# A change to a kernel

A Trainium2 kernel in raw Bass. Each change is traced through the code before it is run; then its result is given, and at the end why.

## The inputs

The reference program's inputs, by name, type and shape:

~~~text
x: float32 [8, 128, 256]
ctx_1024: float32 [8, 128, 128]
fside_BxSx2_0: float32 [8, 128, 2]
mask_BxS2_bf1: bool [8, 128]
g_xattn: float32 [4]
g_ffn: float32 [4]
L0_xattn_Wq: float32 [256, 2048]
L0_xattn_Wk: float32 [128, 2048]
L0_xattn_Wv: float32 [128, 2048]
L0_xattn_Wo: float32 [2048, 256]
L0_xattn_gq: float32 [128]
L0_xattn_gk: float32 [128]
L0_ffn_gate_W_packed: int32 [2048, 128]
L0_ffn_gate_scales: float32 [2048, 8]
L0_ffn_up_W_packed: int32 [2048, 128]
L0_ffn_up_scales: float32 [2048, 8]
L0_ffn_down_W_packed: int32 [256, 1024]
L0_ffn_down_scales: float32 [256, 64]
L1_xattn_Wq: float32 [256, 256]
L1_xattn_bq: float32 [256]
L1_xattn_Wk: float32 [128, 256]
L1_xattn_bk: float32 [256]
L1_xattn_Wv: float32 [128, 256]
L1_xattn_bv: float32 [256]
L1_xattn_Wkv_dca: float32 [128, 512]
L1_xattn_bkv_dca: float32 [512]
L1_xattn_qn_w: float32 [16]
L1_xattn_qn_b: float32 [16]
L1_xattn_kn_w: float32 [16]
L1_xattn_kn_b: float32 [16]
L1_xattn_kn_dca_w: float32 [16]
L1_xattn_kn_dca_b: float32 [16]
L1_xattn_Wo: float32 [256, 256]
L1_xattn_bo: float32 [256]
L1_ffn_input2: float32 [256, 256]
L1_ffn_scale: float32 []
L1_ffn_scale1: float32 []
L2_xattn_Wq: float32 [256, 2048]
L2_xattn_Wk: float32 [128, 1024]
L2_xattn_Wv: float32 [128, 1024]
L2_xattn_Wo: float32 [2048, 256]
L2_ffn_wq_gate: int32 [704, 256]
L2_ffn_s_gate: float32 [704]
L2_ffn_wq_up: int32 [704, 256]
L2_ffn_s_up: float32 [704]
L2_ffn_wq_down: int32 [256, 704]
L2_ffn_s_down: float32 [256]
L3_xattn_Wq: float32 [256, 256]
L3_xattn_Wkv: float32 [128, 512]
L3_xattn_Wout: float32 [256, 256]
L3_xattn_bout: float32 [256]
L3_ffn_gate_w: float32 [16, 256]
L3_ffn_w1: float32 [16, 256, 176]
L3_ffn_w2: float32 [16, 176, 256]
L3_ffn_sw1: float32 [1, 256, 176]
L3_ffn_sw2: float32 [1, 176, 256]
~~~

## The kernel

This version passes the check below. Parts that the changes do not touch are left out, as marked.

~~~python
from contextlib import ExitStack
import concourse.bass as bass
from concourse import mybir
F32 = mybir.dt.float32
BF16 = mybir.dt.bfloat16
I32 = mybir.dt.int32
U32 = mybir.dt.uint32
U8 = mybir.dt.uint8
ALU = mybir.AluOpType
ACT = mybir.ActivationFunctionType
AX = mybir.AxisListType.X
P = 128
B = 8
CB = 4
CT = CB * P
D = 256
STAGES = 16
WIDE, FFN, NARROW, FP8 = "wide", "ffn", "narrow", "fp8"
KIND = [WIDE, FFN, NARROW, FP8, WIDE, FFN, NARROW, FFN]
HEADS = 16
MOE_H = 176
EXPERTS = 16
MOE_ALL = (EXPERTS + 1) * MOE_H
HID2 = 704
NEG = 1e30
RSQRT_SEED = float(0x5F3759DF)
def tile_sizes(total):
    return [min(P, total - i) for i in range(0, total, P)]
TILES = {1: tile_sizes(2048), 5: tile_sizes(HID2), 7: tile_sizes(MOE_ALL)}
FFN_BASE = {n: sum(len(TILES[m // 2]) for m in range(n) if m // 2 in TILES) for n in range(STAGES)}
DOWN_BASE = {n: FFN_BASE[n] - sum(m // 2 in TILES for m in range(n)) for n in range(STAGES)}
class Narrow:
    def __init__(self, s):
        self.s = s
        self.hd = 16 if s == 2 else 8
        self.heads = P // self.hd
        self.keys = 112 if s == 2 else 128
        self.scale = float(self.hd) ** -0.5
        self.groups = self.heads // 4
        order = [(f, g) for f in range(2) for g in range(self.groups)]
        self.order = order + [("dca", 0)] * (s == 2)
        self.n = len(self.order)
        self.batch_base = 0 if s == 2 else B
        self.group_base = 0 if s == 2 else 5 * B
        mid, late = CB * self.n // 2, CB * self.n + 3 * self.n
        self.turn_steps = {mid: (1, 0), mid + 2: (1, 1), late: (2, 0), late + 2: (2, 1)}
    def steps(self):
        for t in range(B):
            for k, (f, g) in enumerate(self.order):
                yield t, f, g, k, self.group_base + t * self.n + k
GATE_LEAD = {1: 0, 5: 0, 7: 8}
DOWN_LAG = 2
def build(nc, dram, out):
    with ExitStack() as ctx:
        def sb(name, shape, dt=F32):
            return ctx.enter_context(nc.sbuf_tensor(name, shape, dt))
        sems = {}
        def sem(name):
            sems[name] = ctx.enter_context(nc.semaphore(name))
            return sems[name]
        bank = [ctx.enter_context(nc.psum_tensor(f"bank{i}", [P, 512], F32)) for i in range(8)]
        consts = sb("consts", [P, 552])
        ident = consts[:, 0:128]
# ... lines 64 to 91 left out
        row_sum = sb("row_sum", [P, HEADS, CB])
        k_ss = sb("k_ss", [P, HEADS, CB])
        any_valid = sb("any_valid", [P, B])
        n_max = sb("n_max", [P, 4, 16])
        n_sum = sb("n_sum", [P, 4, 16])
        score = sb("score", [P, CB, 16])
        route = sb("route", [P, 8, CB * 16])
        A = sb("A", [P, 10240])
        Bw = sb("Bw", [P, 12288])
        H = sb("H", [P, 8192])
        S = sb("S", [P, 5120])
        R = sb("R", [P, 4608])
        X = sb("X", [P, 1024])
        def ring(region, off, n, cols=512):
            return [region[:, off + i * cols:off + (i + 1) * cols] for i in range(n)]
        def split(ap, pattern, **kw):
            return ap.rearrange(pattern, **kw)
        q_ring, q2_ring, p_ring, pt_ring = ring(S, 0, 2), ring(S, 1024, 2), ring(S, 2048, 4), ring(S, 4096, 2)
# ... lines 110 to 151 left out
        ln_w, ln_b = R[:, 1280:1312], R[:, 1312:1344]
        dca_lnw, dca_lnb = R[:, 1344:1360], R[:, 1360:1376]
        out_bias = {2: R[:, 1376:1632], 6: R[:, 1280:1536]}
        q_tok, q_tmp, dca_diff = S[:, 0:256], S[:, 512:768], S[:, 1024:1280]
        nqT = ring(X, 0, 2, 256)
        n_out = X[:, 512:768]
        kbd = [H[:, 2048 * f:2048 * (f + 1)] for f in range(2)]
        vpad = [H[:, 4096 + 2048 * f:4096 + 2048 * (f + 1)] for f in range(2)]
# ... lines 160 to 172 left out
        ln_done, xT_mm, xT_cp = sem("ln_done"), sem("xT_mm"), sem("xT_cp")
        y_ready, resid_done, stored = sem("y_ready"), sem("resid_done"), sem("stored")
# ... lines 175 to 192 left out
        NAR = {s: Narrow(s) for s in (2, 6)}
        def turn_bank(n, f):
            if n == 0 or KIND[(n - 1) // 2] in (WIDE, FP8):
                return f
            if KIND[(n - 1) // 2] == NARROW:
                return 0
            return 4 + f
        DCA_V_STEPS = [3, 4, 6, 7, 9, 10, 12, 13]
        WIDE_INDEX = {0: 0, 1: 1, 8: 2, 9: 3}
# ... lines 202 to 204 left out
            def load(dst, src, what):
                sp.dma_start(dst, src).then_inc(ld[what], 16)
# ... lines 207 to 269 left out
        def _(pe):
            def transpose_x(n, f):
                c = n % 2
                pe.wait_ge(ln_done, n + 1)
                for b in range(CB):
                    src = xn[:, c, b, f::2] if n // 2 == 1 else xn[:, c, b, f * P:(f + 1) * P]
                    mm = nc.tensor.transpose(bank[turn_bank(n, f)][:, b * P:(b + 1) * P], src, ident)
                mm.then_inc(xT_mm, 1)
            def keys0(a, b):
                for g in range(4):
                    u = 4 * b + g
                    if u >= 2:
                        pe.wait_ge(k_cp, 16 * a + u - 1)
                    nc.tensor.matmul(bank[2 + u % 2][:, :], ctxT[:, CB * a + b, :], L0_wk[:, 512 * g:512 * g + 512],
                                     start=True, stop=True).then_inc(k_mm, 1)
# ... lines 285 to 525 left out
            def narrow(n):
# ... lines 527 to 529 left out
                def project(t):
                    bt = na.batch_base + t
                    if bt:
                        pe.wait_ge(n_tok, bt)
                    if t == CB:
                        pe.wait_ge(xT_cp, 2 * n + 4)
                    for f in range(2):
                        mm = nc.tensor.matmul(bank[1][:, 0:256], xT[:, t // CB, f, (t % CB) * P:(t % CB + 1) * P],
                                              nq[s][:, f, :], start=(f == 0), stop=(f == 1))
                    mm.then_inc(n_q, 1)
                def turn(t):
                    bt = na.batch_base + t
                    pe.wait_ge(n_tok, bt + 1)
                    if bt:
                        pe.wait_ge(n_qT, bt)
                    for f in range(2):
                        mm = nc.tensor.transpose(bank[2][:, f * P:(f + 1) * P], q_tok[:, f * P:(f + 1) * P], ident)
                    mm.then_inc(n_tr, 1)
                def finish(t):
                    pe.wait_ge(n_otc, na.batch_base + t + 1)
                    for f in range(2):
                        mm = nc.tensor.matmul(bank[6 + t // 2 % 2][:, (t % 2) * D:(t % 2 + 1) * D],
                                              n_out[:, f * P:(f + 1) * P], nout[s][:, f, :],
                                              start=(f == 0), stop=(f == 1))
                    if t % 2:
                        mm.then_inc(y_ready, 1)
                steps = list(na.steps())
                project(0)
                turn(0)
                for i in range(len(steps) + 5):
                    if i < len(steps):
                        t, f, g, k, gi = steps[i]
                        bt = na.batch_base + t
# ... lines 563 to 575 left out
                        mm.then_inc(n_s, 1)
                        if k == 0 and t + 1 < B:
                            project(t + 1)
                        if k == na.n // 2 and t + 1 < B:
                            turn(t + 1)
                    if i in na.turn_steps:
                        m, f = na.turn_steps[i]
                        if (m, f) != (1, 0):
                            pe.wait_ge(xT_cp, 2 * (n + m) + f)
                        transpose_x(n + m, f)
                    if i >= 5 and steps[i - 5][3] == na.n - 1:
                        finish(steps[i - 5][0])
                    j = i - 3
                    if 0 <= j < len(steps):
                        t, f, g, k, gi = steps[j]
                        pe.wait_ge(n_pn, gi + 1)
                        if gi:
                            pe.wait_ge(n_ptc_a if gi % 2 == 0 else n_ptc_v, (gi + 1) // 2)
                        for u in range(2 if f == "dca" else 4):
                            w = P if f == "dca" else na.keys
                            mm = nc.tensor.transpose(bank[5][0:w, u * P:(u + 1) * P],
                                                     p_ring[gi % 4][:, u * w:(u + 1) * w], ident)
                        mm.then_inc(n_ptm, 1)
                    j = i - 4
                    if 0 <= j < len(steps):
                        t, f, g, k, gi = steps[j]
                        bt = na.batch_base + t
                        dst = bank[7 - t // 2 % 2]
                        pe.wait_ge(n_ptc_a if gi % 2 else n_ptc_v, gi // 2 + 1)
                        if k == 0:
                            if bt:
                                pe.wait_ge(n_otc, bt)
                            if t % 2 == 0:
                                pe.wait_ge(resid_done, 2 * n + t // 2)
                        if f == "dca":
                            for ff in range(2):
                                mm = nc.tensor.matmul(dst[:, ff * P:(ff + 1) * P],
                                                      vdca[:, t, ff * P:(ff + 1) * P],
                                                      pt_ring[gi % 2][:, ff * P:(ff + 1) * P],
                                                      start=False, stop=True, skip_group_check=True)
                        else:
                            pe.wait_ge(n_vpad, 2 * bt + f + 1)
                            for u in range(4):
                                h = 4 * g + u
                                mm = nc.tensor.matmul(dst[:, f * P:(f + 1) * P],
                                                      vpad[f][0:na.keys, h * P:(h + 1) * P],
                                                      pt_ring[gi % 2][0:na.keys, u * P:(u + 1) * P],
                                                      start=(k == 0 and u == 0), stop=(h == na.heads - 1),
                                                      skip_group_check=True)
                        mm.then_inc(n_otm, 1)
# ... lines 626 to 643 left out
        def _(act):
            def copy_xT(n, f):
                act.wait_ge(xT_mm, 2 * n + f + 1)
                dst = xqT[:, f, :] if n // 2 == 3 else xT[:, n % 2, f, :]
                nc.scalar.activation(dst, bank[turn_bank(n, f)][:, :], ACT.Copy).then_inc(xT_cp, 1)
# ... lines 649 to 660 left out
            def keys0(a, b):
                for g in range(4):
                    u = 4 * b + g
                    act.wait_ge(k_mm, 16 * a + u + 1)
                    if u >= 2:
                        act.wait_ge(k_red, 16 * a + u - 1)
                    src = bank[2 + u % 2][:, :]
                    nc.scalar.activation(q2_ring[u % 2], src, ACT.Square).then_inc(k_sq, 1)
                    nc.scalar.activation(heads[:, 4 * g:4 * g + 4, b * P:(b + 1) * P],
                                         src.rearrange("p (h d) -> p h d", h=4), ACT.Copy).then_inc(k_cp, 1)
# ... lines 671 to 755 left out
            def narrow(n):
                s = n // 2
                na = NAR[s]
                def copy_qT(t):
                    bt = na.batch_base + t
                    act.wait_ge(n_tr, bt + 1)
                    nc.scalar.activation(nqT[bt % 2], bank[2][:, 0:256], ACT.Copy).then_inc(n_qT, 1)
                steps = list(na.steps())
                copy_qT(0)
                for i in range(len(steps) + 5):
                    if i < len(steps):
                        t, f, g, k, gi = steps[i]
                        act.wait_ge(n_nb, gi + 1)
                        if gi >= 4:
                            act.wait_ge(n_ptm, gi - 3)
                        if f == "dca":
                            nc.scalar.activation(p_ring[gi % 4][:, 0:256], dca_diff, ACT.Exp,
                                                 scale=na.scale).then_inc(n_ex, 1)
                        else:
                            for u in range(4):
                                cols = slice(u * na.keys, (u + 1) * na.keys)
                                e = nc.scalar.activation(p_ring[gi % 4][:, cols], bank[3 + gi % 2][:, cols], ACT.Exp,
                                                         bias=n_max[:, gi % 4, u:u + 1], scale=na.scale,
                                                         accum_out=n_sum[:, gi % 4, u:u + 1])
                            e.then_inc(n_ex, 1)
                        if k == na.n // 2 and t + 1 < B:
                            copy_qT(t + 1)
                    if i in na.turn_steps:
                        m, f = na.turn_steps[i]
                        copy_xT(n + m, f)
                    j = i - 3
                    if 0 <= j < len(steps) and steps[j][4] % 2:
                        t, f, g, k, gi = steps[j]
                        act.wait_ge(n_ptm, gi + 1)
                        if gi >= 2:
                            act.wait_ge(n_otm, gi - 1)
                        w, m = (P, 256) if f == "dca" else (na.keys, 512)
                        nc.scalar.activation(pt_ring[gi % 2][0:w, 0:m], bank[5][0:w, 0:m], ACT.Copy)\
                            .then_inc(n_ptc_a, 1)
                    j = i - 4
                    if 0 <= j < len(steps) and steps[j][3] == na.n - 1:
                        t, f, g, k, gi = steps[j]
                        act.wait_ge(n_otm, gi + 1)
                        nc.scalar.activation(n_out, bank[7 - t // 2 % 2][:, 0:256], ACT.Copy).then_inc(n_otc, 1)
            act.wait_ge(ld["rows"], 128)
            nc.scalar.activation(tg[:, :], gates[:, :], ACT.Tanh).then_inc(tg_ready, 1)
            act.wait_ge(trig_arg, 1)
            nc.scalar.activation(trig[:, 4:6, :], trig[:, 2:4, :], ACT.Sin).then_inc(trig_sin, 1)
            act.wait_ge(ctxT_mm, 1)
            for i in range(2):
                m = nc.scalar.activation(ctxT[:, 4 * i:4 * i + 4, :].rearrange("p b k -> p (b k)"), bank[4 + i][:, :],
# ... lines 807 to 820 left out
        def _(pool):
            def broadcast(ap, shape):
                return ap.unsqueeze(2).broadcast_to(shape)
            def selection():
                rows = sel.rearrange("p (e j) -> p e j", e=EXPERTS + 1)
                nc.gpsimd.memset(sel, 0.0).then_inc(sel_chain, 1)
                for k in range(3):
                    pool.wait_ge(sel_chain, k + 1)
                    nc.gpsimd.affine_select(out=rows, in_=rows, compare_op=ALU.not_equal, fill=1.0,
                                            base=-(EXPERTS + 1) * k, pattern=[[-1, EXPERTS + 1], [0, MOE_H]],
                                            channel_multiplier=1).then_inc(sel_chain, 1)
# ... lines 832 to 846 left out
            def narrow(n):
                s = n // 2
                na = NAR[s]
                def pad_v(t, f):
                    bt = na.batch_base + t
                    if t == 0:
                        pool.wait_ge(c_v, na.batch_base + B)
                    else:
                        pool.wait_ge(n_otm, na.group_base + (t - 1) * na.n + (f + 1) * na.groups)
                    dst = bass.AP(vpad[f].tensor, vpad[f].offset,
                                  [list(vpad[f].ap[0]), [P + na.hd, na.heads], [1, na.hd]])
                    nc.gpsimd.tensor_copy(
                        dst, v_all[:, t, f * P:(f + 1) * P].rearrange("p (h d) -> p h d", d=na.hd))\
                        .then_inc(n_vpad, 1)
                def spread_k(t):
                    if t == 0:
                        pool.wait_ge(c_kT, na.batch_base + B)
                    else:
                        pool.wait_ge(n_s, na.group_base + (t - 1) * na.n + 2 * na.groups)
                    shape = [P, na.heads, na.keys]
                    nc.gpsimd.tensor_tensor(
                        kbd[1][:, 0:na.heads * na.keys].rearrange("p (h k) -> p h k", h=na.heads),
                        kT_all[:, t, 1, 0:na.keys].unsqueeze(1).broadcast_to(shape),
                        head_mask[s].unsqueeze(2).broadcast_to(shape), ALU.mult).then_inc(n_kbd_g, 1)
# ... lines 871 to 877 left out
                for i, (t, f, g, k, gi) in enumerate(steps):
                    pool.wait_ge(n_rs, gi + 1)
                    m, w = (16, 16) if f == "dca" else (4, na.keys)
                    v = p_ring[gi % 4][:, 0:m * w].rearrange("p (h k) -> p h k", h=m)
                    nc.gpsimd.tensor_tensor(v, v, broadcast(n_sum[:, gi % 4, 0:m], [P, m, w]), ALU.mult)\
                        .then_inc(n_pn, 1)
                    if t and k == 2 * na.groups + 3 - na.n:
                        pad_v(t, 1)
                    if k == na.n - 1 and t + 1 < B:
                        spread_k(t + 1)
                        pad_v(t + 1, 0)
            for n in range(STAGES):
                if n in (2, 10):
                    pool.wait_ge(y_ready, 2 * n)
# ... lines 892 to 906 left out
        def _(dve):
            count = [0]
            def link(ins):
                count[0] += 1
                ins.then_inc(v_chain, 1)
                dve.wait_ge(v_chain, count[0])
            def mark(ins):
                count[0] += 1
                ins.then_inc(v_chain, 1)
                return count[0]
            def tt(o, a, b, op):
                return nc.vector.tensor_tensor(o, a, b, op)
            def ts(o, a, s1, s2, op0, op1=ALU.bypass):
                return nc.vector.tensor_scalar(o, a, s1, s2, op0, op1) if s2 is not None else \
                    nc.vector.tensor_scalar(o, a, s1, None, op0)
            def stt(o, a, s, b, op0, op1):
                return nc.vector.scalar_tensor_tensor(o, a, s, b, op0, op1)
            def rsqrt(dst, v, scale, eps, width, ss_index=0):
                x, y, t = (newton[:, k, 0:width] for k in range(3))
                if ss_index:
                    ts(x, v, scale, eps, ALU.mult, ALU.add).then_inc(ss_read, 1)
                    dve.wait_ge(ss_read, ss_index)
                else:
                    link(ts(x, v, scale, eps, ALU.mult, ALU.add))
                link(ts(t.bitcast(I32), x.bitcast(I32), 1, None, ALU.logical_shift_right))
                link(ts(y.bitcast(I32), t.bitcast(I32), -1.0, RSQRT_SEED, ALU.mult, ALU.add))
                for k in range(3):
                    link(tt(t, y, y, ALU.mult))
                    link(stt(t, t, -0.5, x, ALU.mult, ALU.mult))
                    if k < 2:
                        link(stt(y, t, 1.5, y, ALU.add, ALU.mult))
                return stt(dst, t, 1.5, y, ALU.add, ALU.mult)
            def quantise(v, t, u, scale):
                link(ts(v, v, scale, None, ALU.mult))
                link(ts(t.bitcast(U32), v.bitcast(U32), 0x7F800000, None, ALU.bitwise_and))
                link(ts(t, t, 2.0 ** -6, 1.5 * 2.0 ** 20, ALU.max, ALU.mult))
                link(tt(u, v, t, ALU.add))
                link(tt(v, u, t, ALU.subtract))
                link(ts(t, v, 1.1 * 2.0 ** 119, None, ALU.mult))
                return stt(v, t, 0.0, v, ALU.mult, ALU.add)
            def moments(n):
                c = n % 2
                for b in range(CB):
                    m = mark(nc.vector.bn_stats(stats[:, b, :], x_sb[:, CB * c + b, :]))
                dve.wait_ge(v_chain, m)
                for b in range(CB):
                    m = mark(nc.vector.bn_aggr(mv[:, b, :], stats[:, b, :]))
                dve.wait_ge(v_chain, m)
                link(rsqrt(x_rstd[:, :], mv[:, :, 1], 1.0, 1e-5, CB))
# ... lines 956 to 969 left out
            def layer_norm(n):
                moments(n)
                normalise(n)
            def residual(n, j):
                s, c = n // 2, n % 2
                dve.wait_ge(y_ready, 2 * n + j + 1)
                x = x_sb[:, CB * c + 2 * j:CB * c + 2 * j + 2, :]
                y = bank[6 + j][:, :].rearrange("p (b d) -> p b d", b=2)
                gate = tg[:, s // 2 + 4 * (s % 2):s // 2 + 4 * (s % 2) + 1]
                if s == 3:
                    gate = scales8[:, 2:3]
                if s == 5:
                    if j:
                        dve.wait_ge(resid_done, 2 * n + 1)
                    t = X[:, 0:512].rearrange("p (b d) -> p b d", b=2)
                    link(tt(t, y, down_scale.unsqueeze(1).broadcast_to([P, 2, D]), ALU.mult))
                    i = stt(x, t, gate, x, ALU.mult, ALU.add)
                elif s in (2, 6):
                    t = X[:, 768:1024]
                    link(ts(t, out_bias[s], gate, None, ALU.mult))
                    link(tt(x, x, t.unsqueeze(1).broadcast_to([P, 2, D]), ALU.add))
                    i = stt(x, y, gate, x, ALU.mult, ALU.add)
                else:
                    i = stt(x, y, gate, x, ALU.mult, ALU.add)
                i.then_inc(resid_done, 1)
# ... lines 995 to 1027 left out
            def keys0(a, b):
                for g in range(4):
                    u = 4 * b + g
                    dve.wait_ge(k_sq, 16 * a + u + 1)
                    nc.vector.tensor_reduce(k_ss[:, 4 * g:4 * g + 4, b],
                                            q2_ring[u % 2].rearrange("p (h d) -> p h d", h=4), AX, ALU.add)\
                        .then_inc(k_red, 1)
            def scale_keys0(a):
                dve.wait_ge(k_red, 16 * a + 16)
                flat = k_ss[:, :, :].rearrange("p h b -> p (h b)")
                rsqrt(flat, flat, 1.0 / P, 1e-5, 64).then_inc(k_rstd, 1)
                dve.wait_ge(k_rstd, a + 1)
                dve.wait_ge(k_cp, 16 * a + 16)
                for h in range(0, HEADS, 2):
                    v = heads[:, h, :].rearrange("p (b d) -> p b d", b=CB)
                    tt(v, v, k_ss[:, h, :].unsqueeze(2).broadcast_to([P, CB, P]), ALU.mult)\
                        .then_inc(k_scaled_v, 1)
# ... lines 1045 to 1102 left out
            def cast_ff2():
                dve.wait_ge(ld["ff2"], 128)
                for k, (lo, hi) in enumerate(((0, 1408), (1408, 2816), (2816, 4352))):
                    v = Bw[:, lo:hi]
                    ts(v, v.bitcast(I32), -128.0, None, ALU.add).then_inc(ff2_cast, 1)
# ... lines 1108 to 1121 left out
                def in_top2(dst, v, tie, size, ra, rb):
                    shape = [P, CB, size, size]
                    other, own = v.unsqueeze(2).broadcast_to(shape), v.unsqueeze(3).broadcast_to(shape)
                    link(tt(ra, other, own, ALU.is_equal))
                    link(tt(ra, ra, tie.unsqueeze(1).broadcast_to(shape), ALU.mult))
                    link(tt(rb, other, own, ALU.is_gt))
                    link(tt(ra, ra, rb, ALU.add))
                    link(nc.vector.tensor_reduce(dst, ra, AX, ALU.add))
                    link(ts(dst, dst, 2.0, None, ALU.is_lt))
# ... lines 1131 to 1195 left out
            def quantise_w8():
                flat = w8_raw.rearrange("p k n -> p (k n)")
                dve.wait_ge(ld["L1"], 80)
                link(quantise(flat, w8_tmp[0], w8_tmp[1], scales8[:, 1:2]))
                nc.vector.tensor_copy(w8[:, :, :], w8_raw).then_inc(w8_ready, 1)
            def norm_k(c, j, part):
# ... lines 1202 to 1213 left out
                       ALU.add).then_inc(c_v, 1)
                    centre(v, k_tmp.rearrange("p (h d) -> p h d", d=16), 16)
                else:
                    rescale(v, v, 16, 1e-6, ln_w[:, 16:32].unsqueeze(1), ln_b[:, 16:32].unsqueeze(1), [P, 16, 16])\
                        .then_inc(c_tok, 1)
                    dve.wait_ge(c_tok, t + 1)
            def rope(dst, tmp, src, b):
                pairs = src.rearrange("p (h q e) -> p h q e", q=4, e=2)
                out_ = tmp.rearrange("p (h q e) -> p h q e", q=4, e=2)
                link(tt(dst.rearrange("p (h q) -> p h q", q=8), src.rearrange("p (h q) -> p h q", q=8),
                        cosx[:, b, :, :].rearrange("p q e -> p (q e)").unsqueeze(1).broadcast_to([P, 32, 8]),
                        ALU.mult))
                for e in range(2):
                    link(tt(out_[:, :, :, e], pairs[:, :, :, 1 - e],
                            sinx[:, b, :, e].unsqueeze(1).broadcast_to([P, 32, 4]), ALU.mult))
                return tt(dst, dst, tmp, ALU.add)
            def rope_k(c, j):
                t = CB * c + j
                dve.wait_ge(c_kv, B + t + 1)
                dve.wait_ge(c_tr, B + t)
                i = rope(k_tok, k_tmp, bank[4][:, 0:256], t)
                i.then_inc(c_tok, 1)
                nc.vector.tensor_copy(v_all[:, t, :], bank[4][:, 256:512]).then_inc(c_v, 1)
                dve.wait_ge(c_tok, B + t + 1)
            def centre(v, t, m):
                width = v.shape[-1]
                mean = newton_wide[:, 0, 0:m]
                link(nc.vector.tensor_reduce(mean, v, AX, ALU.add))
                link(ts(mean, mean, -1.0 / width, None, ALU.mult))
                link(tt(v, v, mean.unsqueeze(2).broadcast_to([P, m, width]), ALU.add))
                link(tt(t, v, v, ALU.mult))
                link(nc.vector.tensor_reduce(mean, t, AX, ALU.add))
            def rescale(v, rows, m, eps, w, b, shape):
                width = v.shape[-1]
                mean, rstd = newton_wide[:, 0, 0:m], newton_wide[:, 1, 0:m]
                link(rsqrt(rstd, mean, 1.0 / width, eps, m))
                link(tt(v, v, rstd.unsqueeze(2).broadcast_to([P, m, width]), ALU.mult))
                link(tt(rows, rows, w.broadcast_to(shape), ALU.mult))
                return tt(rows, rows, b.broadcast_to(shape), ALU.add)
            def dca_k_norm():
                dve.wait_ge(dca_mm, B + 1)
                link(tt(dca_tok, bank[5][:, 0:256], dca_bias[:, 0:256], ALU.add))
                v = dca_tok.rearrange("p (h d) -> p h d", d=16)
                centre(v, dca_tmp.rearrange("p (h d) -> p h d", d=16), 16)
                link(rescale(v, v, 16, 1e-6, dca_lnw.unsqueeze(1), dca_lnb.unsqueeze(1), [P, 16, 16]))
                nc.vector.nop().then_inc(dca_norm, 1)
            def dca_k_spread():
                dve.wait_ge(dca_tr, 1)
                for f in range(2):
                    src = bank[5][:, f * P:(f + 1) * P].rearrange("p (b k) -> p b k", b=B)
                    shape = [P, B, 8, 16]
                    tt(kdca[:, f, :, :, :], src.unsqueeze(2).broadcast_to(shape),
                       head_mask[2].unsqueeze(1).unsqueeze(3).broadcast_to(shape), ALU.mult).then_inc(dca_ready, 1)
            def dca_v(b):
                dve.wait_ge(dca_mm, b + 1)
                link(tt(vdca[:, b, :], bank[5][:, 0:256], dca_bias[:, 256:512], ALU.add))
                v = vdca[:, b, :].rearrange("p (f k) -> p f k", f=2)
                tt(v, v, dca_mask.unsqueeze(1).broadcast_to([P, 2, P]), ALU.mult).then_inc(dca_ready, 1)
            def narrow(n):
                s = n // 2
                na = NAR[s]
                def tokens(t, part):
                    bt = na.batch_base + t
                    if part == 0:
                        dve.wait_ge(n_q, bt + 1)
                        if bt:
                            dve.wait_ge(n_tr, bt)
                    v = q_tok.rearrange("p (h d) -> p h d", d=16)
                    if s == 2 and part == 0:
                        link(tt(q_tok, bank[1][:, 0:256], q_bias, ALU.add))
                        centre(v, q_tmp.rearrange("p (h d) -> p h d", d=16), 16)
                    elif s == 2:
                        rescale(v, v, 16, 1e-6, ln_w[:, 0:16].unsqueeze(1), ln_b[:, 0:16].unsqueeze(1),
                                [P, 16, 16]).then_inc(n_tok, 1)
                        dve.wait_ge(n_tok, bt + 1)
                    elif part == 0:
                        rope(q_tok, q_tmp, bank[1][:, 0:256], t).then_inc(n_tok, 1)
                        dve.wait_ge(n_tok, bt + 1)
                def spread_k(t):
                    if t == 0:
                        dve.wait_ge(c_kT, na.batch_base + B)
                    else:
                        dve.wait_ge(n_s, na.group_base + (t - 1) * na.n + na.groups)
                    shape = [P, na.heads, na.keys]
                    tt(kbd[0][:, 0:na.heads * na.keys].rearrange("p (h k) -> p h k", h=na.heads),
                       kT_all[:, t, 0, 0:na.keys].unsqueeze(1).broadcast_to(shape),
                       head_mask[s].unsqueeze(2).broadcast_to(shape), ALU.mult).then_inc(n_kbd_v, 1)
                steps = list(na.steps())
                if s == 2:
                    dve.wait_ge(w8_ready, 1)
                tokens(0, 0)
                tokens(0, 1)
                spread_k(0)
                for i in range(len(steps) + 6):
                    if i < len(steps):
                        t, f, g, k, gi = steps[i]
                        dve.wait_ge(n_s, gi + 1)
                        m, w = (16, 16) if f == "dca" else (4, na.keys)
                        sc = bank[3 + gi % 2][:, 0:m * w].rearrange("p (h k) -> p h k", h=m)
                        top = n_max[:, gi % 4, 0:m]
                        link(nc.vector.tensor_reduce(top, sc, AX, ALU.max))
                        if f == "dca":
                            tt(dca_diff.rearrange("p (h k) -> p h k", h=16), sc,
                               top.unsqueeze(2).broadcast_to([P, 16, 16]), ALU.subtract).then_inc(n_nb, 1)
                        else:
                            ts(top, top, -na.scale, None, ALU.mult).then_inc(n_nb, 1)
                    j = i - 1
                    if 0 <= j < len(steps):
                        t, f, g, k, gi = steps[j]
                        dve.wait_ge(n_ex, gi + 1)
                        m = 16 if f == "dca" else 4
                        total = n_sum[:, gi % 4, 0:m]
                        if f == "dca":
                            link(nc.vector.tensor_reduce(
                                total, p_ring[gi % 4][:, 0:256].rearrange("p (h k) -> p h k", h=16), AX, ALU.add))
                        nc.vector.reciprocal(total, total).then_inc(n_rs, 1)
                    if i >= 5 and i - 5 < len(steps) and steps[i - 5][3] == na.n - 1 and steps[i - 5][0] % 2:
                        t = steps[i - 5][0]
                        residual(n + t // CB, t // 2 % 2)
                        if t % CB == CB - 1:
                            dve.wait_ge(resid_done, 2 * n + 2 + 2 * (t // CB))
                            layer_norm(n + 2 + t // CB)
                    if i == na.n - 1:
                        layer_norm(n + 1)
                    j = i - 3
                    if 0 <= j < len(steps) and steps[j][4] % 2 == 0:
                        t, f, g, k, gi = steps[j]
                        dve.wait_ge(n_ptm, gi + 1)
                        if gi >= 2:
                            dve.wait_ge(n_otm, gi - 1)
                        w, m = (P, 256) if f == "dca" else (na.keys, 512)
                        nc.vector.tensor_copy(pt_ring[gi % 2][0:w, 0:m], bank[5][0:w, 0:m]).then_inc(n_ptc_v, 1)
                    if i < len(steps):
                        t, f, g, k, gi = steps[i]
                        if t + 1 < B:
                            if k <= 1:
                                tokens(t + 1, k)
                            if k == na.n // 2:
                                spread_k(t + 1)
# ... lines 1353 to 1355 left out
            layer_norm(0)
            dve.wait_ge(ld["rows"], 128)
            ts(gqk[:, 2:3], gqk[:, 0:1], gqk[:, 1:2], float(P) ** -0.5, ALU.mult, ALU.mult).then_inc(gqk_set, 1)
            ang, turns, args = trig[:, 0, :], trig[:, 1, :], trig[:, 2:4, :]
# ... lines 1360 to 1420 left out
def kernel(**inputs):
# ... lines 1422 to 1426 left out
    def by_rows(w, p=128):
        return w.reshape(-1, p, w.shape[-1]).transpose(1, 0, 2).reshape(p, -1)
    def by_pairs(w):
        return np.concatenate([w[:, 0::2], w[:, 1::2]], 1)
    def pad_rows(w, rows):
        return np.concatenate([w, np.zeros((rows - w.shape[0],) + w.shape[1:], w.dtype)], 0)
    def by_heads(w, heads):
        return w.reshape(w.shape[0], heads, -1).transpose(2, 1, 0).reshape(w.shape[1] // heads, -1)
# ... lines 1435 to 1466 left out
    for name, a in host.items():
        a = np.ascontiguousarray(a)
        arrays["in_" + name] = a
        dram[name] = nc.dram_tensor("in_" + name, a.shape, _mybir.dt.from_np(a.dtype), kind="ExternalInput").ap()
    out = nc.dram_tensor("out_x", (8, 128, 256), _mybir.dt.float32, kind="ExternalOutput").ap()
# ... lines 1472 to 1475 left out
~~~

## The check

Each version is built for the chip and then run in the instruction-level simulator with its race detector on. The run must end, and the outputs must be finite and agree with the reference within bounds. A version can fail by a data race, a semaphore race, a deadlock, NaN or inf, wrong values, a read of memory that it has not written, or a refusal by the build. The simulator fills memory that was never written with NaN and refuses most reads of bytes that still belong to an earlier tile.

## Change 1, to the kernel above

~~~diff
--- before.py
+++ after.py
@@ -29,6 +29,7 @@
 TILES = {1: tile_sizes(2048), 5: tile_sizes(HID2), 7: tile_sizes(MOE_ALL)}
 FFN_BASE = {n: sum(len(TILES[m // 2]) for m in range(n) if m // 2 in TILES) for n in range(STAGES)}
 DOWN_BASE = {n: FFN_BASE[n] - sum(m // 2 in TILES for m in range(n)) for n in range(STAGES)}
+TURN_LAG, OUT_LAG = 4, 5
 class Narrow:
     def __init__(self, s):
         self.s = s
@@ -40,6 +41,7 @@
         order = [(f, g) for f in range(2) for g in range(self.groups)]
         self.order = order + [("dca", 0)] * (s == 2)
         self.n = len(self.order)
+        self.q_step = 4
         self.batch_base = 0 if s == 2 else B
         self.group_base = 0 if s == 2 else 5 * B
         mid, late = CB * self.n // 2, CB * self.n + 3 * self.n
@@ -92,8 +94,8 @@
         row_sum = sb("row_sum", [P, HEADS, CB])
         k_ss = sb("k_ss", [P, HEADS, CB])
         any_valid = sb("any_valid", [P, B])
-        n_max = sb("n_max", [P, 4, 16])
-        n_sum = sb("n_sum", [P, 4, 16])
+        n_max = sb("n_max", [P, 6, 16])
+        n_sum = sb("n_sum", [P, 6, 16])
         score = sb("score", [P, CB, 16])
         route = sb("route", [P, 8, CB * 16])
         A = sb("A", [P, 10240])
@@ -153,6 +155,7 @@
         dca_lnw, dca_lnb = R[:, 1344:1360], R[:, 1360:1376]
         out_bias = {2: R[:, 1376:1632], 6: R[:, 1280:1536]}
         q_tok, q_tmp, dca_diff = S[:, 0:256], S[:, 512:768], S[:, 1024:1280]
+        np_ring, npt_ring = ring(S, 2048, 6), ring(R, 3072, 2)
         nqT = ring(X, 0, 2, 256)
         n_out = X[:, 512:768]
         kbd = [H[:, 2048 * f:2048 * (f + 1)] for f in range(2)]
@@ -195,7 +198,7 @@
             if n == 0 or KIND[(n - 1) // 2] in (WIDE, FP8):
                 return f
             if KIND[(n - 1) // 2] == NARROW:
-                return 0
+                return 2
             return 4 + f
         DCA_V_STEPS = [3, 4, 6, 7, 9, 10, 12, 13]
         WIDE_INDEX = {0: 0, 1: 1, 8: 2, 9: 3}
@@ -542,12 +545,16 @@
                     pe.wait_ge(n_tok, bt + 1)
                     if bt:
                         pe.wait_ge(n_qT, bt)
+                    if t == CB // 2 + 1:
+                        pe.wait_ge(xT_cp, 2 * n + 4)
                     for f in range(2):
                         mm = nc.tensor.transpose(bank[2][:, f * P:(f + 1) * P], q_tok[:, f * P:(f + 1) * P], ident)
                     mm.then_inc(n_tr, 1)
                 def finish(t):
                     pe.wait_ge(n_otc, na.batch_base + t + 1)
                     for f in range(2):
+                        if f == 0 and t % 2 == 0:
+                            pe.wait_ge(resid_done, 2 * n + max(t // 2 - 1, 0))
                         mm = nc.tensor.matmul(bank[6 + t // 2 % 2][:, (t % 2) * D:(t % 2 + 1) * D],
                                               n_out[:, f * P:(f + 1) * P], nout[s][:, f, :],
                                               start=(f == 0), stop=(f == 1))
@@ -556,7 +563,7 @@
                 steps = list(na.steps())
                 project(0)
                 turn(0)
-                for i in range(len(steps) + 5):
+                for i in range(len(steps) + OUT_LAG + 1):
                     if i < len(steps):
                         t, f, g, k, gi = steps[i]
                         bt = na.batch_base + t
@@ -576,16 +583,17 @@
                         mm.then_inc(n_s, 1)
                         if k == 0 and t + 1 < B:
                             project(t + 1)
-                        if k == na.n // 2 and t + 1 < B:
+                        if k == na.q_step and t + 1 < B:
                             turn(t + 1)
                     if i in na.turn_steps:
                         m, f = na.turn_steps[i]
                         if (m, f) != (1, 0):
                             pe.wait_ge(xT_cp, 2 * (n + m) + f)
                         transpose_x(n + m, f)
-                    if i >= 5 and steps[i - 5][3] == na.n - 1:
-                        finish(steps[i - 5][0])
-                    j = i - 3
+                    j = i - OUT_LAG - 1
+                    if j >= 0 and steps[j][3] == na.n - 1:
+                        finish(steps[j][0])
+                    j = i - TURN_LAG
                     if 0 <= j < len(steps):
                         t, f, g, k, gi = steps[j]
                         pe.wait_ge(n_pn, gi + 1)
@@ -594,24 +602,22 @@
                         for u in range(2 if f == "dca" else 4):
                             w = P if f == "dca" else na.keys
                             mm = nc.tensor.transpose(bank[5][0:w, u * P:(u + 1) * P],
-                                                     p_ring[gi % 4][:, u * w:(u + 1) * w], ident)
+                                                     np_ring[gi % 6][:, u * w:(u + 1) * w], ident)
                         mm.then_inc(n_ptm, 1)
-                    j = i - 4
+                    j = i - OUT_LAG
                     if 0 <= j < len(steps):
                         t, f, g, k, gi = steps[j]
                         bt = na.batch_base + t
-                        dst = bank[7 - t // 2 % 2]
+                        dst = bank[0]
                         pe.wait_ge(n_ptc_a if gi % 2 else n_ptc_v, gi // 2 + 1)
                         if k == 0:
                             if bt:
                                 pe.wait_ge(n_otc, bt)
-                            if t % 2 == 0:
-                                pe.wait_ge(resid_done, 2 * n + t // 2)
                         if f == "dca":
                             for ff in range(2):
                                 mm = nc.tensor.matmul(dst[:, ff * P:(ff + 1) * P],
                                                       vdca[:, t, ff * P:(ff + 1) * P],
-                                                      pt_ring[gi % 2][:, ff * P:(ff + 1) * P],
+                                                      npt_ring[gi % 2][:, ff * P:(ff + 1) * P],
                                                       start=False, stop=True, skip_group_check=True)
                         else:
                             pe.wait_ge(n_vpad, 2 * bt + f + 1)
@@ -619,7 +625,7 @@
                                 h = 4 * g + u
                                 mm = nc.tensor.matmul(dst[:, f * P:(f + 1) * P],
                                                       vpad[f][0:na.keys, h * P:(h + 1) * P],
-                                                      pt_ring[gi % 2][0:na.keys, u * P:(u + 1) * P],
+                                                      npt_ring[gi % 2][0:na.keys, u * P:(u + 1) * P],
                                                       start=(k == 0 and u == 0), stop=(h == na.heads - 1),
                                                       skip_group_check=True)
                         mm.then_inc(n_otm, 1)
@@ -762,41 +768,41 @@
                     nc.scalar.activation(nqT[bt % 2], bank[2][:, 0:256], ACT.Copy).then_inc(n_qT, 1)
                 steps = list(na.steps())
                 copy_qT(0)
-                for i in range(len(steps) + 5):
+                for i in range(len(steps) + OUT_LAG):
                     if i < len(steps):
                         t, f, g, k, gi = steps[i]
                         act.wait_ge(n_nb, gi + 1)
-                        if gi >= 4:
-                            act.wait_ge(n_ptm, gi - 3)
+                        if gi >= 6:
+                            act.wait_ge(n_ptm, gi - 5)
                         if f == "dca":
-                            nc.scalar.activation(p_ring[gi % 4][:, 0:256], dca_diff, ACT.Exp,
+                            nc.scalar.activation(np_ring[gi % 6][:, 0:256], dca_diff, ACT.Exp,
                                                  scale=na.scale).then_inc(n_ex, 1)
                         else:
                             for u in range(4):
                                 cols = slice(u * na.keys, (u + 1) * na.keys)
-                                e = nc.scalar.activation(p_ring[gi % 4][:, cols], bank[3 + gi % 2][:, cols], ACT.Exp,
-                                                         bias=n_max[:, gi % 4, u:u + 1], scale=na.scale,
-                                                         accum_out=n_sum[:, gi % 4, u:u + 1])
+                                e = nc.scalar.activation(np_ring[gi % 6][:, cols], bank[3 + gi % 2][:, cols], ACT.Exp,
+                                                         bias=n_max[:, gi % 6, u:u + 1], scale=na.scale,
+                                                         accum_out=n_sum[:, gi % 6, u:u + 1])
                             e.then_inc(n_ex, 1)
-                        if k == na.n // 2 and t + 1 < B:
+                        if k == na.q_step and t + 1 < B:
                             copy_qT(t + 1)
                     if i in na.turn_steps:
                         m, f = na.turn_steps[i]
                         copy_xT(n + m, f)
-                    j = i - 3
+                    j = i - TURN_LAG
                     if 0 <= j < len(steps) and steps[j][4] % 2:
                         t, f, g, k, gi = steps[j]
                         act.wait_ge(n_ptm, gi + 1)
                         if gi >= 2:
                             act.wait_ge(n_otm, gi - 1)
                         w, m = (P, 256) if f == "dca" else (na.keys, 512)
-                        nc.scalar.activation(pt_ring[gi % 2][0:w, 0:m], bank[5][0:w, 0:m], ACT.Copy)\
+                        nc.scalar.activation(npt_ring[gi % 2][0:w, 0:m], bank[5][0:w, 0:m], ACT.Copy)\
                             .then_inc(n_ptc_a, 1)
-                    j = i - 4
+                    j = i - OUT_LAG
                     if 0 <= j < len(steps) and steps[j][3] == na.n - 1:
                         t, f, g, k, gi = steps[j]
                         act.wait_ge(n_otm, gi + 1)
-                        nc.scalar.activation(n_out, bank[7 - t // 2 % 2][:, 0:256], ACT.Copy).then_inc(n_otc, 1)
+                        nc.scalar.activation(n_out, bank[0][:, 0:256], ACT.Copy).then_inc(n_otc, 1)
             act.wait_ge(ld["rows"], 128)
             nc.scalar.activation(tg[:, :], gates[:, :], ACT.Tanh).then_inc(tg_ready, 1)
             act.wait_ge(trig_arg, 1)
@@ -878,14 +884,14 @@
                 for i, (t, f, g, k, gi) in enumerate(steps):
                     pool.wait_ge(n_rs, gi + 1)
                     m, w = (16, 16) if f == "dca" else (4, na.keys)
-                    v = p_ring[gi % 4][:, 0:m * w].rearrange("p (h k) -> p h k", h=m)
-                    nc.gpsimd.tensor_tensor(v, v, broadcast(n_sum[:, gi % 4, 0:m], [P, m, w]), ALU.mult)\
+                    v = np_ring[gi % 6][:, 0:m * w].rearrange("p (h k) -> p h k", h=m)
+                    nc.gpsimd.tensor_tensor(v, v, broadcast(n_sum[:, gi % 6, 0:m], [P, m, w]), ALU.mult)\
                         .then_inc(n_pn, 1)
-                    if t and k == 2 * na.groups + 3 - na.n:
-                        pad_v(t, 1)
+                    for f in range(2):
+                        if t and k == (f + 1) * na.groups + OUT_LAG - 1 - na.n:
+                            pad_v(t, f)
                     if k == na.n - 1 and t + 1 < B:
                         spread_k(t + 1)
-                        pad_v(t + 1, 0)
             for n in range(STAGES):
                 if n in (2, 10):
                     pool.wait_ge(y_ready, 2 * n)
@@ -1214,7 +1220,7 @@
                        ALU.add).then_inc(c_v, 1)
                     centre(v, k_tmp.rearrange("p (h d) -> p h d", d=16), 16)
                 else:
-                    rescale(v, v, 16, 1e-6, ln_w[:, 16:32].unsqueeze(1), ln_b[:, 16:32].unsqueeze(1), [P, 16, 16])\
+                    rescale(v, 16, 1e-6, ln_w[:, 16:32].unsqueeze(1), ln_b[:, 16:32].unsqueeze(1), [P, 16, 16])\
                         .then_inc(c_tok, 1)
                     dve.wait_ge(c_tok, t + 1)
             def rope(dst, tmp, src, b):
@@ -1235,27 +1241,32 @@
                 i.then_inc(c_tok, 1)
                 nc.vector.tensor_copy(v_all[:, t, :], bank[4][:, 256:512]).then_inc(c_v, 1)
                 dve.wait_ge(c_tok, B + t + 1)
-            def centre(v, t, m):
+            def subtract_mean(v, mean, m):
                 width = v.shape[-1]
-                mean = newton_wide[:, 0, 0:m]
                 link(nc.vector.tensor_reduce(mean, v, AX, ALU.add))
                 link(ts(mean, mean, -1.0 / width, None, ALU.mult))
                 link(tt(v, v, mean.unsqueeze(2).broadcast_to([P, m, width]), ALU.add))
+            def square_sum(v, t, total):
                 link(tt(t, v, v, ALU.mult))
-                link(nc.vector.tensor_reduce(mean, t, AX, ALU.add))
-            def rescale(v, rows, m, eps, w, b, shape):
-                width = v.shape[-1]
+                link(nc.vector.tensor_reduce(total, t, AX, ALU.add))
+            def weigh(v, rstd, w, b, shape):
+                link(tt(v, v, rstd.unsqueeze(2).broadcast_to(shape), ALU.mult))
+                link(tt(v, v, w.broadcast_to(shape), ALU.mult))
+                return tt(v, v, b.broadcast_to(shape), ALU.add)
+            def centre(v, t, m):
+                mean = newton_wide[:, 0, 0:m]
+                subtract_mean(v, mean, m)
+                square_sum(v, t, mean)
+            def rescale(v, m, eps, w, b, shape):
                 mean, rstd = newton_wide[:, 0, 0:m], newton_wide[:, 1, 0:m]
-                link(rsqrt(rstd, mean, 1.0 / width, eps, m))
-                link(tt(v, v, rstd.unsqueeze(2).broadcast_to([P, m, width]), ALU.mult))
-                link(tt(rows, rows, w.broadcast_to(shape), ALU.mult))
-                return tt(rows, rows, b.broadcast_to(shape), ALU.add)
+                link(rsqrt(rstd, mean, 1.0 / v.shape[-1], eps, m))
+                return weigh(v, rstd, w, b, shape)
             def dca_k_norm():
                 dve.wait_ge(dca_mm, B + 1)
                 link(tt(dca_tok, bank[5][:, 0:256], dca_bias[:, 0:256], ALU.add))
                 v = dca_tok.rearrange("p (h d) -> p h d", d=16)
                 centre(v, dca_tmp.rearrange("p (h d) -> p h d", d=16), 16)
-                link(rescale(v, v, 16, 1e-6, dca_lnw.unsqueeze(1), dca_lnb.unsqueeze(1), [P, 16, 16]))
+                link(rescale(v, 16, 1e-6, dca_lnw.unsqueeze(1), dca_lnb.unsqueeze(1), [P, 16, 16]))
                 nc.vector.nop().then_inc(dca_norm, 1)
             def dca_k_spread():
                 dve.wait_ge(dca_tr, 1)
@@ -1279,12 +1290,17 @@
                         if bt:
                             dve.wait_ge(n_tr, bt)
                     v = q_tok.rearrange("p (h d) -> p h d", d=16)
+                    mean, rstd = newton_wide[:, 0, 0:16], newton_wide[:, 1, 0:16]
                     if s == 2 and part == 0:
                         link(tt(q_tok, bank[1][:, 0:256], q_bias, ALU.add))
-                        centre(v, q_tmp.rearrange("p (h d) -> p h d", d=16), 16)
+                        subtract_mean(v, mean, 16)
+                    elif s == 2 and part == 1:
+                        square_sum(v, q_tmp.rearrange("p (h d) -> p h d", d=16), mean)
+                    elif s == 2 and part == 2:
+                        link(rsqrt(rstd, mean, 1.0 / 16, 1e-6, 16))
                     elif s == 2:
-                        rescale(v, v, 16, 1e-6, ln_w[:, 0:16].unsqueeze(1), ln_b[:, 0:16].unsqueeze(1),
-                                [P, 16, 16]).then_inc(n_tok, 1)
+                        weigh(v, rstd, ln_w[:, 0:16].unsqueeze(1), ln_b[:, 0:16].unsqueeze(1),
+                              [P, 16, 16]).then_inc(n_tok, 1)
                         dve.wait_ge(n_tok, bt + 1)
                     elif part == 0:
                         rope(q_tok, q_tmp, bank[1][:, 0:256], t).then_inc(n_tok, 1)
@@ -1301,16 +1317,16 @@
                 steps = list(na.steps())
                 if s == 2:
                     dve.wait_ge(w8_ready, 1)
-                tokens(0, 0)
-                tokens(0, 1)
+                for part in range(4):
+                    tokens(0, part)
                 spread_k(0)
-                for i in range(len(steps) + 6):
+                for i in range(len(steps) + OUT_LAG + 2):
                     if i < len(steps):
                         t, f, g, k, gi = steps[i]
                         dve.wait_ge(n_s, gi + 1)
                         m, w = (16, 16) if f == "dca" else (4, na.keys)
                         sc = bank[3 + gi % 2][:, 0:m * w].rearrange("p (h k) -> p h k", h=m)
-                        top = n_max[:, gi % 4, 0:m]
+                        top = n_max[:, gi % 6, 0:m]
                         link(nc.vector.tensor_reduce(top, sc, AX, ALU.max))
                         if f == "dca":
                             tt(dca_diff.rearrange("p (h k) -> p h k", h=16), sc,
@@ -1322,31 +1338,31 @@
                         t, f, g, k, gi = steps[j]
                         dve.wait_ge(n_ex, gi + 1)
                         m = 16 if f == "dca" else 4
-                        total = n_sum[:, gi % 4, 0:m]
+                        total = n_sum[:, gi % 6, 0:m]
                         if f == "dca":
                             link(nc.vector.tensor_reduce(
-                                total, p_ring[gi % 4][:, 0:256].rearrange("p (h k) -> p h k", h=16), AX, ALU.add))
+                                total, np_ring[gi % 6][:, 0:256].rearrange("p (h k) -> p h k", h=16), AX, ALU.add))
                         nc.vector.reciprocal(total, total).then_inc(n_rs, 1)
-                    if i >= 5 and i - 5 < len(steps) and steps[i - 5][3] == na.n - 1 and steps[i - 5][0] % 2:
-                        t = steps[i - 5][0]
+                    if i > OUT_LAG and i - OUT_LAG - 1 < len(steps) and steps[i - OUT_LAG - 1][3] == na.n - 1 and steps[i - OUT_LAG - 1][0] % 2:
+                        t = steps[i - OUT_LAG - 1][0]
                         residual(n + t // CB, t // 2 % 2)
                         if t % CB == CB - 1:
                             dve.wait_ge(resid_done, 2 * n + 2 + 2 * (t // CB))
                             layer_norm(n + 2 + t // CB)
                     if i == na.n - 1:
                         layer_norm(n + 1)
-                    j = i - 3
+                    j = i - TURN_LAG
                     if 0 <= j < len(steps) and steps[j][4] % 2 == 0:
                         t, f, g, k, gi = steps[j]
                         dve.wait_ge(n_ptm, gi + 1)
                         if gi >= 2:
                             dve.wait_ge(n_otm, gi - 1)
                         w, m = (P, 256) if f == "dca" else (na.keys, 512)
-                        nc.vector.tensor_copy(pt_ring[gi % 2][0:w, 0:m], bank[5][0:w, 0:m]).then_inc(n_ptc_v, 1)
+                        nc.vector.tensor_copy(npt_ring[gi % 2][0:w, 0:m], bank[5][0:w, 0:m]).then_inc(n_ptc_v, 1)
                     if i < len(steps):
                         t, f, g, k, gi = steps[i]
                         if t + 1 < B:
-                            if k <= 1:
+                            if k <= 3:
                                 tokens(t + 1, k)
                             if k == na.n // 2:
                                 spread_k(t + 1)
~~~

### Trace

1. Hunks in order.
 - `TURN_LAG, OUT_LAG = 4, 5` and `q_step = 4` are new.
 - `n_max` and `n_sum` grow from 4 to 6 slots.
 - `np_ring` (S 2048, 6 slots) and `npt_ring` (R 3072, 2 slots) are new.
 - `turn_bank` returns 2 instead of 0 after NARROW.
 - PE: `turn` gains an `xT_cp` wait and `finish` gains a `resid_done` wait. Lags move to 4, 5 and 6, the accumulator is `bank[0]`, and the old `resid_done` wait goes.
 - ACT: new slots and lags, and it reads `bank[0]`.
 - Pool: new slots and a new `pad_v` schedule.
 - DVE: `centre` and `rescale` are split, tokens run in four parts, with new slots and lags.

2. Shapes. For s=2: groups 2, n=5, 40 steps, turn_steps 10, 12, 35, 37. For s=6: groups 4, n=8, 64 steps, turn_steps 16, 18, 56, 58. `np_ring` ends at 2048+3072=5120, the exact width of S. `npt_ring` ends at 4096, inside R's 4608. In S, `q_tok`, `q_tmp` and `dca_diff` end at 1280, so there is no overlap with these three. The visible R names end at 1632; those in lines 110 to 151 are left out, so R 3072:4096 cannot be checked. Growth is 256 bytes per partition, and the total cannot be formed.

3. Are six slots protected? ACT at gi=6 waits `n_ptm >= gi - 5` = 1, so the transposes of step 0 have completed. They waited `n_pn >= 1`, so Pool has finished with slot 0 of both the ring and `n_sum`. At gi=40 (s=6) it waits for 35, already reached. DVE writes `n_max[gi % 6]` after its own wait for `n_ex` of earlier steps, which covers gi-6. The slots are ordered.

4. Does the chain of lags close on itself? PE iteration i issues scores i, turn, `finish` of i-6, transposes of i-4, then output of i-5. Transposes of i-4 need `n_pn` i-3, which needs `n_rs` from DVE iteration i-3. They also need the copy of i-5, made in iteration i-1 by ACT or DVE. That copy waits `n_otm >= gi - 1`, the output of gi-2, issued at PE iteration gi+3, one before the copy at gi+4. Output at gi+5 finds the copy issued. There is no cycle, with n odd or even, since 40 steps keep the parity of gi at s=6.

5. Loop ends. PE runs len+6 trips: at the last, i=45 for s=2, j=39 gives `finish(7)`. ACT runs len+5, so j=i-5 reaches 39. DVE runs len+7 and guards `i - OUT_LAG - 1 < len(steps)`. Residual for t=7 falls at i=45, after PE's `finish` in trip 45. No tail step is lost and no index overruns.

6. `bank[0]` is now the sole accumulator. At k=0 PE waits `n_otc >= bt`, so ACT has read the previous batch. Step 0 has `start=(k == 0 and u == 0)`, which clears the bank's bits; the f=1 columns then overwrite first and accumulate later, and dca adds with start=False. The Trainium skill's PSUM page states that clearing covers the whole bank, and only one group family lives here. Is anything else in bank 0 during narrow? The old x transposes would have been, but `turn_bank` for n=5, 6, 13 and 14 now gives 2. Earlier stages' use of bank 0 is in omitted lines; the first write comes in trip 5, after n_s, n_pn and n_ptc chains.

7. `n_out` reuse: ACT writes batch t after `n_otm` of its last step. `finish(t-1)` was issued on PE before that matmul, and the TensorE page has matmuls finishing in program order. The write cannot overtake the read.

8. Banks 6 and 7 lost the wait at k=0. `finish(t)` waits `2 * n + max(t // 2 - 1, 0)`. t=0: 2n, all of stage n-1. t=2, bank 7: 2n, including residual(n-1,1). t=4, bank 6: 2n+1, residual(n,0). t=6: 2n+2, residual(n,1). DVE issued the t=4 requirement at trip last(1)+6, far earlier. Both values and progress hold.

9. Bank 2 now holds query turns and x transposes; is there a read by ACT under a PE write?
 - s=2: turn(2) is in trip 9 and ACT copies it in its trip 9. `transpose_x(n+1,0)` in trip 10 has no wait of its own beyond `ln_done`. Scores of t=2, k=0 come first in trip 10 and consume `nqT[0]`, so they need `n_qT`; the wait itself is in lines 563 to 575, left out.
 - (1,1) in trip 12 waits `xT_cp` 2n+3. turn(3) in trip 14 waits 2n+4, that is both copies.
 - (2,0) in trip 35 follows turn(7) in trip 34 with the same scores ahead; (2,1) waits 2n+5.
 - s=6: trips 16, 18 and 20 repeat the pattern, and 56 and 58 follow turn(7) in trip 52.
 As far as the printed lines show, the bank is handed over correctly.

10. Pool. `for f in range(2)` overwrites the tuple's f, but m and w were taken before. For s=2, `pad_v(t,0)` is at k=1 and `pad_v(t,1)` at k=3; for s=6, k=0 and k=4. s=2, t=1: trip 6 waits `n_otm >= 2`, output of step 1, PE trip 6. Trip 8 waits 4, output of step 3, PE trip 8. s=6, t=1: Pool trip 8 waits base+4, step 3, PE trip 8; trip 12 waits base+8, step 7, PE trip 12. Consumers are later: output of step 5 in PE trip 10 waits `n_vpad` 3, which is the third pad. The count order f=0, f=1 matches `2 * bt + f + 1`. Pool never needs a PE trip that needs this pad.

11. Tokens. Part k runs in DVE trips k=0..3; `n_tok` comes at part 3, and PE's turn at k=4 is one trip on. Could the mean or rstd in `newton_wide` be overwritten between parts? The visible work between is max, reciprocal and copies. `rsqrt` uses `newton`; whether that shares bytes with `newton_wide` is left out, but the old `rescale` already passed one to the other. For s=2 the layer norm of trip 25 (k=0) and that of trip 4 (k=4) lie outside the parts. `normalise` is left out. Each part ends in a `link`, so same-engine reads are fenced. For s=6 parts 1 to 3 match no branch, and part 0 increments once.

12. `q_tok` is rewritten at part 0 after `n_tr >= bt`; bank 1 is rewritten by project after `n_tok >= bt`. `copy_qT(t+1)` at k=4 writes `nqT[(t+1) % 2]`, last read by batch t-1 scores, which PE had finished before the turn counted by `n_tr`. s=2 scores of t+1 start in the next trip, and ACT's copy needs only `n_nb` of the current one. No stall.

13. Helpers. `weigh` multiplies by rstd, then w, then adds b, the same arithmetic as before when rows is v. Both visible callers drop the extra argument.

14. Weighing: no printed line yields a fault. The riskiest new access is the x transpose into bank 2, closed for the turns by `pe.wait_ge(xT_cp, 2 * n + 4)` and `n_qT`. The residue is what else lives in R 3072:4096, and any hidden user of banks 0 or 2; a clash there that nothing orders would show as a data race. The forecast is a pass.

Verdict before the run: it passes the check (chance of passing: 77 in 100).

### Result

The version passed the check.

## Why change 1 passed

A near version failed with a data race:

~~~text
PsumBankConflict: PSUM bank conflict (core 0): PE WRITE(bank2) and the earlier Activation READ(bank2) both use PSUM bank 2, partitions 0-31, and nothing orders them: the earlier instruction is Activation instruction #438 and engine PE is only synchronized with Activation instructions through #437.
Prior Instruction I-6245 : ACT Activation wait:S[xT_mm]>=12 out=[dt.float32@xT_set+1536:[[2048, 128], [1, 512]]] in=[dt.float32@bank2_set:[[512, 128], [1, 512]], 0, 1, 0] func=ActivationFunctionType.Copy  update:S[xT_cp]++1
[cut]
~~~

From that version to this one:

~~~diff
--- before.py
+++ after.py
@@ -546,5 +546,5 @@
                     if bt:
                         pe.wait_ge(n_qT, bt)
-                    if t == CB + 1:
+                    if t == CB // 2 + 1:
                         pe.wait_ge(xT_cp, 2 * n + 4)
                     for f in range(2):
~~~

Moving the post-narrow x transposes to bank 2 (`return 2`) makes them share it with the query turns. For n=4, PE runs `transpose_x(5, 1)` in trip 12, and ACT reads the bank in `copy_xT(5, 1)` after its trip-12 Exps. `turn(3)` overwrites bank 2 in trip 14 (t=2, k=`q_step`=4). Its `n_qT` wait of 3 covers only `copy_qT(2)`, from trip 9. The line that orders it is `if t == CB // 2 + 1:` with `pe.wait_ge(xT_cp, 2 * n + 4)`: t=3, value 12, which `copy_xT(5, 1)` supplies.

The near version waits only at `t == CB + 1`, t=5, so turn(3) goes unguarded. Its message names the ACT read `wait:S[xT_mm]>=12` with output `xT_set+1536`. That fits `2 * n + f + 1` for stage 5, f=1, and slice `xT[:, 1, 1, :]`. The PE writer is not named; it is likely turn(3). #437 is likely the last Exp of step 12, directly before the copy.

The deciding rule comes from the message: two engines on one PSUM bank and quadrant need an order. The PSUM page gives the same rule and calls the collision a hardware error. The two x transposes themselves are separated by `pe.wait_ge(xT_cp, 2 * (n + m) + f)`, value 11 for the second.

The trace in hindsight. The forecast was right. Step 9 decided it, with turn(3) in trip 14 waiting for 2n+4. Step 11 is false in "The visible work between is max, reciprocal and copies": for s=2 `spread_k(t + 1)` runs at k=2, between parts 2 and 3. It is false too in "Each part ends in a `link`": part 3 ends with `.then_inc(n_tok, 1)` and a wait on `n_tok`. Step 12 is false in "ACT's copy needs only `n_nb` of the current one": `copy_qT` also waits `n_tr` for bt + 1. None of these changes the outcome. Steps 2, 6, 9 and 11 rested partly on left-out lines: R 3072:4096, bank 0 users, the score waits, `newton_wide` and `normalise`. The pass settles these for the simulator only.

To carry over. When a transpose is moved into a PSUM bank that a periodic writer already uses, find the first trip of that writer after the move's last reader and check that its wait covers that reader's count, not merely a later trip's.
